# A change to a kernel

A Trainium2 kernel in raw Bass. Each change is traced through the code before it is run; then its result is given, and at the end why.

## The inputs

The reference program's inputs, by name, type and shape:

~~~text
x: float32 [6250, 256]
src: int32 [100000]
dst: int32 [100000]
edge_attr_4: float32 [100000, 4]
edge_attr_8: float32 [100000, 8]
node_vec1: float32 [6250, 1]
L0_gnn_W_gc: float32 [256, 256]
L0_gnn_b_gc: float32 [256]
L0_gnn_W_res: float32 [256, 256]
L0_gnn_b_res: float32 [256]
L0_gnn_Wg: float32 [256, 64]
L0_gnn_bg: float32 [64]
L0_gnn_w1: float32 [64, 256, 512]
L0_gnn_b1: float32 [64, 512]
L0_gnn_w2: float32 [64, 512, 256]
L0_gnn_b2: float32 [64, 256]
L0_gnn_gamma: float32 [256]
L0_gnn_beta: float32 [256]
L1_gnn_w_neigh: float32 [256, 256]
L1_gnn_w_self: float32 [256, 256]
L1_gnn_b_self: float32 [256]
L2_gnn_W_conv: float32 [256, 128]
L2_gnn_b_conv: float32 [128]
L2_gnn_W_lin: float32 [128, 256]
L2_gnn_b_lin: float32 [256]
L3_gnn_sc_w0: float32 [64, 64]
L3_gnn_sc_w1: float32 [64, 64]
L3_gnn_lin1_w0: float32 [64, 64]
L3_gnn_lin1_w1: float32 [64, 64]
L3_gnn_fc_w1: float32 [8, 64]
L3_gnn_fc_w2: float32 [64, 256]
L3_gnn_lin2_w00: float32 [64, 64]
L3_gnn_lin2_w01: float32 [64, 64]
L3_gnn_lin2_w10: float32 [64, 64]
L3_gnn_lin2_w11: float32 [64, 64]
~~~

## The kernel

This version passes the check below. Parts that the changes do not touch are left out, as marked.

~~~python
from contextlib import ExitStack
import numpy as np
import concourse.bass as bass
from concourse import mybir
F32 = mybir.dt.float32
I32 = mybir.dt.int32
U32 = mybir.dt.uint32
BF16 = mybir.dt.bfloat16
ALU = mybir.AluOpType
ACT = mybir.ActivationFunctionType
AX_X = mybir.AxisListType.X
ds = bass.ds
N = 6250
E = 100000
D = 256
P = 125
T = N // P
Q = 128
# ... lines 19 to 27 left out
X_EXP = 64
# ... lines 29 to 32 left out
MUL = 64
# ... lines 34 to 38 left out
    def __init__(self, eng, sem, base=0):
        self.eng, self.sem, self.base, self.n = eng, sem, base, 0
# ... lines 41 to 44 left out
def for_tiles(eng, count, body, ahead=(), ring=2, turns=False):
    def call(f, t, b, turn):
        f(t, b, turn if turns else is_zero(turn))
    def step(t, b, turn, last_b):
        for lead, f in ahead:
            if last_b is None or last_b + lead < ring:
                call(f, t + lead, (b + lead) % ring, turn + (b + lead) // ring)
        call(body, t, b, turn)
    for lead in sorted({k for k, _ in ahead}, reverse=True):
        for k, f in ahead:
            if k == lead:
                for t in range(k):
                    call(f, t, t % ring, 0)
    for t in range(ring):
        step(t, t, 0, None)
    if count > 2 * ring:
        with eng.Fori(1, count // ring - 1) as i:
            for b in range(ring):
# ... lines 63 to 68 stand in the diff
        skip_runtime_bounds_check_because="the table of windows is clamped to these bounds where it is written")[1]
def is_zero(turn):
    return isinstance(turn, int) and turn == 0
def carry_wait(eng, sem):
    eng.sem_inc(sem, 1)
def dram(nc, name, shape, dt=F32):
    return nc.dram_tensor(name, shape, dt, kind="Internal").ap()
def bc(ap, axis, shape):
    return ap.unsqueeze(axis).broadcast_to(shape)
class Net:
    def __init__(self, nc, ctx, a):
        self.nc, self.a = nc, a
        def sb(name, shape, dt=F32):
            return ctx.enter_context(nc.sbuf_tensor(name, shape, dt))
        self.x = sb("x_res", [P, T, D])
        self.acc_full = sb("acc", [Q, T * 2 * D])
        self.acc = self.acc_full[0:P, :]
# ... lines 86 to 99 left out
        self.ones = sb("ones", [Q, Q])
# ... lines 101 to 103 left out
        self.ra = sb("ra", [P, T])
        self.rb = sb("rb", [P, T])
        self.root_out = sb("root_out", [P, T])
        self.root_in = sb("root_in", [P, T])
        self.root_loop = sb("root_loop", [P, T])
        self.mean_in = sb("mean_in", [P, T])
        self.rc = sb("rc", [P, T])
        self.rstd = sb("rstd", [P, T])
        self.nmr = sb("nmr", [P, T])
        self.eps = sb("eps", [Q, 1])
        self.bank = [ctx.enter_context(nc.psum_tensor(f"bank{i}", [Q, 512], F32)) for i in range(8)]
# ... lines 115 to 119 left out
class Phase:
    def __init__(self, net, name):
        self.net, self.nc, self.name = net, net.nc, name
# ... lines 123 to 131 left out
    def sb(self, name, shape, dt=F32):
        return self.ctx.enter_context(self.nc.sbuf_tensor(f"{self.name}_{name}", shape, dt))
    def sem(self, name):
        sem = self.nc.alloc_semaphore(f"{self.name}_{name}")
        self.net.used.append(sem)
        return sem
# ... lines 138 to 163 left out
def prepare(net, buf):
    a = net.a
    COLS = 8
    with net.phase("prep") as ph:
# ... lines 168 to 181 left out
        CLEAR = 18
        zero, s_clear = ph.sb("zero", [Q, CLEAR * D]), ph.sem("clear")
# ... lines 184 to 186 left out
        below, count = net.below, ph.sb("count", [P, T])
# ... lines 188 to 195 left out
        s_const, s_x, s_ids = ph.sem("const"), ph.sem("x"), [ph.sem("src"), ph.sem("dst")]
# ... lines 197 to 199 left out
        s_past, s_sum, s_copies, s_zero = ph.sem("past"), ph.sem("sum"), ph.sem("copies"), ph.sem("zero")
# ... lines 201 to 337 left out
def group_edges(net):
# ... lines 339 to 348 left out
    with net.phase("group") as ph:
        count, offset, junk = ph.sb("count", [P, T]), ph.sb("offset", [P, T]), ph.sb("junk", [P, T])
        to = [ph.sb(f"to{b}", [P, 1], I32) for b in (0, 1)]
        rec = [(ph.sb(f"ids{b}", [P, 2], I32), ph.sb(f"attr{b}", [P, 4]), ph.sb(f"scal{b}", [P, 8])) for b in (0, 1)]
        rows = [ph.sb(f"rows{b}", [P, 8]) for b in (0, 1)]
        cols = [ph.sb(f"cols{b}", [8, P]) for b in (0, 1)]
        s_step, s_count, s_offset, s_place = ph.sem("step"), ph.sem("count"), ph.sem("offset"), ph.sem("place")
        s_rec, s_to, s_sent = [ph.sem("rec0"), ph.sem("rec1")], ph.sem("to"), [ph.sem("sent0"), ph.sem("sent1")]
        s_idle, s_grouped, s_rows = ph.sem("idle"), ph.sem("grouped"), [ph.sem("rows0"), ph.sem("rows1")]
        s_turned, s_flat, s_stored = ph.sem("turned"), ph.sem("flat"), [ph.sem("stored0"), ph.sem("stored1")]
        def unordered(eng):
            return eng.If(eng.value_load(net.flag[0:1, 0:1], min_val=0, max_val=E) > 0)
        with ph.block() as block:
            @block.vector
            def _(dve):
                with unordered(dve):
# ... lines 365 to 380 left out
                    def stage(t, b, first):
                        if not first:
                            dve.wait_ge(s_sent[b], (t - b) * 24)
                        dve.tensor_copy(to[b][:, :], place[:, ds(t, 1)]).then_inc(s_to, 1)
                    for_tiles(dve, EC, stage)
                    def copy(t, b, first):
                        dve.wait_ge(s_turned, t + 1)
                        if not first:
                            dve.wait_ge(s_stored[b], (t - b) * 8)
                        dve.tensor_copy(cols[b][:, :], net.bank[b][0:8, 0:P]).then_inc(s_flat, 1)
                    for_tiles(dve, EC, copy)
            @block.tensor
            def _(pe):
                with unordered(pe):
                    pe.wait_ge(s_count, 1)
                    pe.matmul(net.bank[0][0:P, 0:T], net.tri[0:P, 0:P], count[:, :], start=True, stop=False,
                              skip_group_check=True)
                    pe.matmul(net.bank[0][0:P, 1:T], net.ones[0:P, 0:P], net.below[:, 0:T - 1], start=False, stop=True,
                              skip_group_check=True).then_inc(s_offset, 1)
                    def turn(t, b, first):
                        pe.wait_ge(s_rows[b], (t - b) * 8 + 16)
                        if not first:
                            pe.wait_ge(s_flat, t - 1)
                        pe.transpose(net.bank[b][0:8, 0:P], rows[b][:, :], net.ident[0:P, 0:P]).then_inc(s_turned, 1)
                    for_tiles(pe, EC, turn)
            @block.sync
            def _(sp):
                with unordered(sp):
                    def load(t, b, first):
# ... lines 410 to 436 left out
            def _(act):
                with unordered(act):
                    def store(t, b, first):
                        act.wait_ge(s_flat, t + 1)
                        act.dma_start(net.scal_t[:, ds(P * t, P)], cols[b][:, :]).then_inc(s_stored[b], 16)
                    for_tiles(act, EC, store)
                    for b in (0, 1):
                        act.wait_ge(s_stored[b], 8 * EC)
def load_windows(net):
    with net.phase("windows") as ph:
# ... lines 447 to 449 left out
        s_got, s_flat, s_turned = ph.sem("got"), ph.sem("flat"), ph.sem("turned")
        of_src, of_dst = net.bank[0:2], net.bank[2:4]
        with ph.block() as block:
# ... lines 453 to 459 left out
            def _(dve):
# ... lines 461 to 465 left out
                dve.wait_ge(s_turned, 2 * GROUPS_W)
# ... lines 467 to 471 left out
            def _(pe):
                for g in range(GROUPS_W):
                    pe.wait_ge(s_flat, 2 * g + 2)
                    k, c = divmod(g, GROUPS_W // 2)
                    for of, to in ((src[g], of_src[k]), (dst[g], of_dst[k])):
                        pe.transpose(to[:, WG * c:WG * (c + 1)], of[:, :], net.ident[0:WG, 0:WG]).then_inc(s_turned, 1)
def node_row(view, t):
    return view[:, ds(t, 1), :].rearrange("p a d -> p (a d)")
STORE = 5
HOT_W = 126
def tiles_of(table, first):
    return table[ds(P * first, P * STORE), :].rearrange("(t p) d -> p t d", p=P)
def aggregate(net, tag, table, degrees=False, split=False, root=None, shift=None):
    sums = D + 1 if degrees else D
    acc = net.acc_view(D)
    GROUPS = 4
    PER = WPI // GROUPS
    AHEAD = 12
    HOTS, HOT_AHEAD = 8, 6
    BANKS = 4
    with net.phase(tag) as ph:
        msg = [ph.sb(f"msg{r}", [Q, sums]) for r in range(WPI)]
        hot = [ph.sb(f"hot{r}", [Q, HOT_W]) for r in range(HOTS)]
        idx = [ph.sb(f"idx{g}", [Q, PER], I32) for g in range(GROUPS)]
# ... lines 496 to 508 stand in the diff
            shift_cols = ph.sb("shift_cols", [Q, P])
        loads = 1 + len(root[1]) if root else 3 if shift else 0
        if split:
            whole = ph.sb("whole", [Q, SPLIT])
            parts = [ph.sb(f"part{k}", [Q, SPLIT], BF16) for k in range(3)]
            s_whole, s_parts, s_split = ph.sem("whole"), ph.sem("parts"), ph.sem("split")
            flat_in = net.scal_t.rearrange("k n -> (k n)").rearrange("(p c) -> p c", p=Q)
            flat_out = [net.scal_parts[k].rearrange("k n -> (k n)").rearrange("(p c) -> p c", p=Q) for k in range(3)]
# ... lines 517 to 519 left out
        with ph.block() as block:
            @block.gpsimd
            def _(pool):
                if degrees:
                    for r in range(WPI):
                        pool.memset(msg[r][:, D:sums], 1.0).then_inc(s_ones, 1)
                def body(i, tile, last):
                    for g in range(GROUPS):
                        pool.wait_ge(s_idx, GROUPS * i + g + 1)
                        carry_wait(pool, s_idle)
                        for r in range(PER):
                            pool.indirect_dma_start(
                                out=msg[PER * g + r][:, 0:D], out_offset=None, in_=table[:, :],
# ... lines 533 to 536 left out
            def _(dve):
                def stage(i, r):
                    if r % PER == 0:
                        dve.wait_ge(s_sum, WPI * i + r + PER)
                        dve.tensor_copy(idx[r // PER][:, :].bitcast(F32),
                                        net.src_w[:, ds(WPI * i + r, PER)].bitcast(F32)).then_inc(s_idx, 1)
# ... lines 543 to 545 left out
                def add(i, w, tile):
                    dve.wait_ge(s_sum, WPI * i + w + 1 + WPI)
                    dve.wait_ge(s_add, WPI * i + w + BANKS)
                    row, bank = node_row(acc, tile), net.bank[w % BANKS]
                    if degrees:
                        count = net.deg_in[:, ds(tile, 1)]
                        dve.tensor_tensor(count, count, bank[0:P, D:D + 1], ALU.add)
                    dve.tensor_tensor(row, row, bank[0:P, 0:D], ALU.add).then_inc(s_add, 1)
# ... lines 554 to 564 left out
                def body(i, tile, last):
                    tiles = load_values(dve, net.win_tab[0:1, ds(WPI * i, WPI)], T - 1)
                    for w in range(WPI):
# ... lines 568 to 578 left out
                        if w == 11 and tile and root and to_x:
                            dve.wait_ge(s_root, i + 1)
                            row = node_row(net.x, i)
                            dve.tensor_tensor(row, row, side[0:P, 0:D], ALU.add).then_inc(s_rooted, 1)
                        if w == 11 and tile and shift:
                            row = node_row(net.x, i)
# ... lines 585 to 589 left out
                dve.sem_inc(s_add, BANKS)
                if degrees:
                    dve.memset(net.deg_in[:, :], 0.0).then_inc(s_const, 1)
                    dve.wait_ge(s_const, 1)
                if shift:
                    dve.wait_ge(s_ones, 16 * loads)
                    dve.tensor_scalar(shift_cols[:, :], net.ones[:, 0:P], shift_c[:, :], None, ALU.mult).then_inc(s_const, 1)
                    dve.wait_ge(s_root, 1)
                iterations(dve, body)
            @block.tensor
            def _(pe):
                pe.sem_inc(s_sum, WPI)
                if degrees:
                    pe.wait_ge(s_ones, WPI + 16 * loads)
                else:
                    pe.wait_ge(s_ones, 16 * loads)
                if shift:
                    pe.wait_ge(s_const, 1)
                    pe.matmul(side[0:P, 0:D], shift_cols[:, :], shift_w[:, :], start=True, stop=False)
                    pe.matmul(side[0:P, 0:D], net.ones[0:1, 0:P], shift_b[:, :], start=False, stop=True).then_inc(s_root, 1)
                def body(i, tile, last):
                    for w in range(WPI):
                        pe.wait_ge(s_hot, WPI * i + w + 1)
                        pe.wait_ge(s_add, WPI * i + w + 1)
                        pe.wait_ge(s_msg[w], 16 * i + 16)
# ... lines 615 to 640 stand in the diff
                            act.dma_start(flat_out[k][:, ds(SPLIT * i, SPLIT)], parts[k][:, :]).then_inc(s_parts, 16)
                if root or split:
                    iterations(act, body)
                if split:
                    act.wait_ge(s_parts, 48 * STEPS + 48)
            @block.sync
            def _(sp):
                if root:
                    sp.dma_start(root_w[:, :, :], in_chunks(weights)).then_inc(s_ones, 16)
                    for k, b in enumerate(biases):
                        sp.dma_start(root_b[k:k + 1, :], b.unsqueeze(0)).then_inc(s_ones, 16)
                if shift:
                    sp.dma_start(shift_c[:, :], conv_b.unsqueeze(1)).then_inc(s_ones, 16)
                    sp.dma_start(shift_w[:, :], lin_w).then_inc(s_ones, 16)
                    sp.dma_start(shift_b[:, :], lin_b.unsqueeze(0)).then_inc(s_ones, 16)
                if split:
                    sp.sem_inc(s_split, 5)
                    sp.sem_inc(s_parts, 48)
                    with sp.Fori(0, STEPS) as i:
                        sp.wait_ge(s_split, 5 * i + 5)
                        sp.dma_start(whole[:, :], flat_in[:, ds(SPLIT * i, SPLIT)]).then_inc(s_whole, 16)
def node_cols(net, t):
    return net.acc_full[:, T * D:2 * T * D].rearrange("p (t d) -> p t d", d=D)[:, ds(t, 1), 0:2 * P].rearrange(
# ... lines 664 to 675 stand in the diff
        s_w, s_made, s_w_ready = ph.sem("w"), ph.sem("made"), ph.sem("w_ready")
# ... lines 677 to 798 stand in the diff
        cols = [ph.sb(f"cols{b}", [Q, chunks, P]) for b in (0, 1)]
        turned, product = net.bank[0:2], net.bank[2:4]
        s_w, s_staged, s_turned, s_copied = ph.sem("w"), ph.sem("staged"), ph.sem("turned"), ph.sem("copied")
        s_product, s_finished, s_step = ph.sem("product"), ph.sem("finished"), ph.sem("step")
        s_stored, s_before = [ph.sem("stored0"), ph.sem("stored1")], ph.sem("before")
        loads = load(None, ph, None)
        with ph.block() as block:
            @block.sync
            def _(sp):
                load(sp, ph, s_w)
                if store:
                    def body(g, b, first):
                        sp.wait_ge(s_finished, STORE * g + STORE)
                        sp.dma_start(tiles_of(store[0], STORE * g), store[1][b][:, :, :]).then_inc(s_stored[b], 16)
                    for_tiles(sp, T // STORE, body)
                    for b in (0, 1):
                        sp.wait_ge(s_stored[b], 16 * (T // STORE // 2))
            @block.scalar
            def _(act):
                def body(t, b, first):
                    if before:
                        act.wait_ge(s_before, t + 1)
                    if not first:
                        act.wait_ge(s_turned, t - 1)
                    stage(act, t, rows[b]).then_inc(s_staged, 1)
                for_tiles(act, T, body)
            @block.tensor
            def _(pe):
                def turn(t, b, first):
                    pe.wait_ge(s_staged, t + 1)
                    for c in range(chunks):
                        mm = pe.transpose(turned[b][:, c * P:(c + 1) * P], rows[b][:, c * Q:(c + 1) * Q],
                                          net.ident[0:P, 0:P])
                    mm.then_inc(s_turned, 1)
                def body(t, b, first):
                    pe.wait_ge(s_copied, t + 1)
                    if not first:
                        pe.wait_ge(s_finished, t - 1)
                    products(pe, cols[b], product[b]).then_inc(s_product, 1)
# ... lines 838 to 840 left out
            def _(dve):
                def copy(t, b, turn):
                    dve.wait_ge(s_turned, t + 1)
                    to, of = cols[b % 2][:, :, :].rearrange("p c n -> p (c n)"), turned[b % 2][:, 0:chunks * P]
                    if "bias" in net.got:
                        ins = dve.tensor_scalar(to, of, net.got["bias"][:, :], None, ALU.add)
                    else:
                        ins = dve.tensor_copy(to, of)
                    ins.then_inc(s_copied, 1)
                def body(t, b, turn):
                    dve.wait_ge(s_product, t + 1)
                    if store and b % STORE == 0 and not is_zero(turn):
                        dve.wait_ge(s_stored[b // STORE], 16 * turn)
                    step = Chain(dve, s_step, t * steps)
                    row = store[1][b // STORE][:, b % STORE, :] if store else None
                    finish(dve, step, t, row, product[b % 2]).then_inc(s_finished, 1)
                    assert step.n == steps
# ... lines 858 to 860 left out
                for_tiles(dve, T, body, ahead=((4, prior), (1, copy)) if before else ((1, copy),), ring=2 * STORE,
                          turns=True)
def loader(*items):
    def load(sp, ph, sem):
# ... lines 865 to 869 left out
        for name, _, pairs in items:
# ... lines 871 to 880 left out
def experts(net, buf, outb):
    nc, a = net.nc, net.a
    xm = net.acc_view(D)
    with ExitStack() as ctx:
        def sb(name, shape, dt=F32):
            return ctx.enter_context(nc.sbuf_tensor(f"moe_{name}", shape, dt))
# ... lines 887 to 901 left out
        def stage(act, t, rows):
            return act.activation(rows[:, :], node_row(xm, t), ACT.Copy)
        def products(pe, cols, po):
            for c in (0, 1):
                mm = pe.matmul(po[0:P, 0:X_EXP], cols[:, c, :], net.got["wg"][:, c, :], start=(c == 0), stop=(c == 1))
            return mm
# ... lines 908 to 919 left out
            before = ph.sb("before", [P, T, X_EXP])
# ... lines 921 to 927 left out
            s_rows, s_diff, s_exp, s_zero = ph.sem("rows"), ph.sem("diff"), ph.sem("exp"), ph.sem("zero")
# ... lines 929 to 1020 left out
            s_idle = ph.sem("idle")
            s_row, s_to, s_sent = ph.sem("row"), ph.sem("to"), [ph.sem("sent0"), ph.sem("sent1")]
# ... lines 1023 to 1025 left out
                    def body(t, b, first):
                        if not first:
                            act.wait_ge(s_sent[b], (t - b) * 16)
                        act.activation(row[b][:, :], node_row(xm, t), ACT.Copy).then_inc(s_row, 1)
# ... lines 1030 to 1032 left out
                    def body(t, b, first):
                        if not first:
                            dve.wait_ge(s_sent[b], (t - b) * 16)
                        dve.tensor_copy(to[b][:, :].bitcast(F32), node_row(put, t).bitcast(F32)).then_inc(s_to, 1)
# ... lines 1037 to 1051 left out
        with net.phase("ffn") as ph:
            R = RING = 6
            KD, KH = D // Q, HID // Q
# ... lines 1055 to 1060 left out
            ones = ph.sb("ones", [3, Q], BF16)
# ... lines 1062 to 1069 left out
            s_turned, s_copied, s_hidden, s_gelu = ph.sem("turned"), ph.sem("copied"), ph.sem("hidden"), ph.sem("gelu")
            s_product, s_res, s_stored = ph.sem("product"), ph.sem("res"), [ph.sem("st0"), ph.sem("st1")]
# ... lines 1072 to 1087 left out
                    def body(t, b, turn):
                        e = pool.value_load(exp_tab[0:1, ds(t, 1)], min_val=0, max_val=X_EXP - 1)
                        r = b % R
                        if not is_zero(turn):
                            pool.wait_ge(s_product, t - R + 1)
                        pool.dma_start(rows[r][:, :], buf[ds(Q * t, Q), :]).then_inc(s_in[r], 16)
                        pool.dma_start(b2[r][:, :], net.b2_parts[:, ds(e, 1), :].rearrange("k e d -> k (e d)")).then_inc(s_in[r], 16)
# ... lines 1095 to 1149 left out
                    def copy(t, b, turn):
                        dve.wait_ge(s_turned, t + 1)
                        if not (is_zero(turn) and b < 2):
                            dve.wait_ge(s_hidden, t - 1)
                        dve.tensor_copy(cols[b % 2][:, :, :].rearrange("p c n -> p (c n)"),
                                        turned[b % 2][:, 0:D]).then_inc(s_copied, 1)
                    def body(t, b, turn):
                        dve.wait_ge(s_product, t + 1)
                        if not (is_zero(turn) and b < 2):
                            dve.wait_ge(s_stored[b % 2], 8 * (t - b % 2))
                        dve.tensor_copy(res[b % 2][:, :], product[b % 2][:, 0:D]).then_inc(s_res, 1)
                    for_tiles(dve, MT, body, ahead=((2, copy),), ring=RING, turns=True)
        with net.phase("take") as ph:
            R = 5
            got = [[ph.sb(f"got{b}{k}", [P, D]) for k in (0, 1)] for b in range(R)]
            of = [ph.sb(f"of{b}", [P, 2], I32) for b in range(R)]
            s_idle = ph.sem("idle")
            s_of, s_got, s_y, s_step = ph.sem("of"), [ph.sem(f"got{b}") for b in range(R)], ph.sem("y"), ph.sem("step")
# ... lines 1168 to 1185 left out
                    def body(t, b, turn):
                        dve.wait_ge(s_got[b], 32 * turn + 32)
                        step = Chain(dve, s_step, t)
                        y = node_row(xm, t)
                        step(dve.scalar_tensor_tensor(y, got[b][0][:, :], gate[:, ds(t, 1), 0], y, ALU.mult, ALU.add))
                        dve.scalar_tensor_tensor(y, got[b][1][:, :], gate[:, ds(t, 1), 1], y,
                                                 ALU.mult, ALU.add).then_inc(s_y, 1)
# ... lines 1193 to 1195 left out
                    def body(t, b, turn):
                        pe.wait_ge(s_y, t + 1)
                        pe.matmul(net.bank[0][0:P, 0:D], net.ones[0:P, 0:P], node_row(xm, t),
                                  start=is_zero(t), stop=is_zero(t - (T - 1)))
# ... lines 1200 to 1207 left out
        mean, scale = ph.sb("mean", [P, D]), ph.sb("scale", [P, D])
        gamma, beta = ph.sb("gamma", [P, D]), ph.sb("beta", [P, D])
        s_w, s_all, s_step, s_yc, s_sq = ph.sem("w"), ph.sem("all"), ph.sem("step"), ph.sem("yc"), ph.sem("sq")
        s_var, s_root, s_beta = ph.sem("var"), ph.sem("root"), ph.sem("beta")
# ... lines 1212 to 1256 left out
def tensor_product_edges(net, table):
    a = net.a
    acc = net.acc_view(2 * D)
    R = 8
    with net.phase("tp") as ph:
# ... lines 1262 to 1274 left out
        s_idx, s_src, s_idle = ph.sem("idx"), [ph.sem(f"src{r}") for r in range(R)], ph.sem("idle")
# ... lines 1276 to 1282 left out
        with ph.block() as block:
            @block.sync
            def _(sp):
# ... lines 1286 to 1289 left out
                for k in range(3):
                    for m in range(3):
                        row = 8 * (3 * k + m)
# ... lines 1293 to 1306 left out
                def body(w, b, first):
                    if b % 2 == 0:
                        pool.wait_ge(s_idx, w + 2)
                        carry_wait(pool, s_idle)
                    pool.indirect_dma_start(
                        out=src[b][:, :], out_offset=None, in_=table[:, :],
                        in_offset=bass.IndirectOffsetOnAxis(ap=idx[b // 2][:, b % 2:b % 2 + 1], axis=0)).then_inc(s_src[b], 16)
# ... lines 1314 to 1321 left out
                def body(w, b, first):
                    act.wait_ge(s_hot, w + 1)
                    act.wait_ge(s_attr[b], 4 * (w - b) + 32)
                    if not fresh(first, b, 4):
                        act.wait_ge(s_sum, w - 3)
                    for c in range(4):
                        ins = act.activation(hots[b % 4][:, c, :], hot[b][:, :], ACT.Copy, scale=attr[b][:, c:c + 1])
                    ins.then_inc(s_hots, 1)
                for_tiles(act, WINDOWS, body, ahead=((2, hidden),), ring=R)
            @block.tensor
            def _(pe):
# ... lines 1333 to 1343 left out
                def body(w, b, first):
# ... lines 1345 to 1351 left out
                    for c in range(3):
                        mm = pe.matmul(out[:, 4 + c:8:3 - c, :], h[:, 1 + c, :], m[:, 4:6 + c:1 + c, :],
# ... lines 1354 to 1360 left out
            def _(dve):
                dve.wait_ge(s_fc, 16 * 5)
                split_parts(Chain(dve, s_fc1), dve, [part[:, :] for part in fc1_parts], fc1[:, :])
                dve.tensor_scalar(fc2[:, 0:3, :], fc2[:, 0:3, :], 1.679 * MUL ** -0.5, None, ALU.mult).then_inc(s_fcs, 1)
                dve.tensor_scalar(fc2[:, 3, :], fc2[:, 3, :], 1.679 * MUL ** -0.5 * 3 ** -0.5, None, ALU.mult).then_inc(s_fcs, 1)
                def stage(w, b, first):
# ... lines 1367 to 1374 left out
                def add(w, tile, bank, very_first):
                    dve.wait_ge(s_sum, w + 1)
                    if not very_first:
                        dve.wait_ge(s_add, w)
                    row = node_row(acc, tile)
                    dve.tensor_tensor(row, row, bank[0:P, :], ALU.add).then_inc(s_add, 1)
                def body(w, b, first):
# ... lines 1382 to 1388 left out
                    dve.tensor_tensor(m[:, 0:8:4, :], wv[:, 0:2, :], sv[:, 0:1, :].broadcast_to([Q, 2, MUL]), ALU.mult)
                    quad = m.rearrange("p (g k) n -> p g k n", g=2)[:, :, 1:4, :]
                    dve.tensor_tensor(quad, bc(wv[:, 2:4, :], 2, [Q, 2, 3, MUL]),
                                      bc(sv[:, 1:4, :], 1, [Q, 2, 3, MUL]), ALU.mult).then_inc(s_msg, 1)
# ... lines 1393 to 1397 left out
                for_tiles(dve, WINDOWS, body, ahead=((4, stage),), ring=R)
# ... lines 1399 to 1401 left out
def gnn_kernel(nc, a, out):
    with ExitStack() as ctx:
        net = Net(nc, ctx, a)
        table0, table1 = dram(nc, "table0", [N, D]), dram(nc, "table1", [N, D])
        table2, table3 = dram(nc, "table2", [N, D]), dram(nc, "table3", [N, D])
        buf, outb = dram(nc, "token_rows", [TOK_ROWS, D]), dram(nc, "expert_rows", [TOK_ROWS, D])
        prepare(net, buf)
        group_edges(net)
        load_windows(net)
        acc512 = net.acc_view(2 * D)
        sums, rest = net.acc[:, 0:T * D], net.acc[:, T * D:2 * T * D]
        def relu_norm(act, t, rows):
            return act.activation(rows[:, :], node_row(net.x, t), ACT.Relu, bias=net.nmr[:, ds(t, 1)],
                                  scale=net.rstd[:, ds(t, 1)])
        def two_products(pe, cols, po):
# ... lines 1417 to 1439 stand in the diff
                mm = pe.matmul(made[:, c * D:(c + 1) * D], net.got["conv_t"][:, c * Q:(c + 1) * Q], net.got["lin"][:, :],
                               start=(c == 0), stop=True, skip_group_check=True)
            return mm
        table_stage(net, "tab2", table2, loader(
# ... lines 1444 to 1450 stand in the diff
        def stage3(act, t, rows):
            relu_norm3 = dict(bias=net.nmr[:, ds(t, 1)], scale=net.rstd[:, ds(t, 1)])
            xr = node_row(net.x, t)
            act.activation(rows[:, 0:MUL], xr[:, 0:MUL], ACT.Relu, **relu_norm3)
            return act.activation(rows[:, MUL:D].rearrange("p (c u) -> p c u", c=3),
                                  xr[:, MUL:D].rearrange(parts, c=3), ACT.Relu, **relu_norm3)
        def products3(pe, cols, po):
            w = net.got["w"]
            for c in (0, 1):
                of = cols[:, c * P:(c + 1) * P]
                pe.matmul(po[0:P, c * Q:(c + 1) * Q], of, w[:, c, :], start=(c == 0), stop=True, skip_group_check=True)
# ... lines 1462 to 1469 stand in the diff
            x1 = xr[:, MUL:D].rearrange(parts, c=3)
# ... lines 1471 to 1478 stand in the diff
            def stage4(act, t, rows):
                of = node_row(acc512, t).rearrange("p (b u) -> p b u", u=MUL)
                to = rows[:, :].rearrange("p (b u) -> p b u", u=MUL)
                act.activation(to[:, 0, :], of[:, 0, :], ACT.Copy)
                act.activation(to[:, 1, :], of[:, 7, :], ACT.Copy)
                act.activation(to[:, 2:8:2, :], of[:, 4:7, :], ACT.Copy)
                return act.activation(to[:, 3:8:2, :], of[:, 1:4, :], ACT.Copy)
            def products4(pe, cols, po):
                w = net.got["w"]
                for c in range(4):
                    mm = pe.matmul(po[0:P, c * MUL:(c + 1) * MUL], cols[:, c, :], w[:, min(c, 1), :], start=(c == 0),
                                   stop=True, skip_group_check=True)
                return mm
            def finish4(dve, step, t, row, po):
                xr = node_row(net.x, t)
                sc = net.rc[:, ds(t, 1)]
                dve.scalar_tensor_tensor(row[:, 0:MUL], po[0:P, 0:MUL], sc, xr[:, 0:MUL], ALU.mult, ALU.add)
                return dve.scalar_tensor_tensor(row[:, MUL:D].rearrange(parts, c=3),
                                                po[0:P, MUL:D].rearrange("p (c u) -> p c u", c=3), sc,
                                                xr[:, MUL:D].rearrange(parts, c=3), ALU.mult, ALU.add)
            node_stage(net, "node4", 4, loader(("w", [Q, 2, MUL], lambda w: [
                (w[MUL * h:MUL * (h + 1), k, :], a["L3_gnn_lin2_w" + n][:, :])
                for k, h, n in ((0, 0, "00"), (0, 1, "01"), (1, 0, "10"), (1, 1, "11"))])),
                stage4, products4, finish4, steps=0, store=(out, out4))
def root_of_degree(net, tag, degree, wanted):
    with net.phase(tag) as ph:
        s_clip, s_root, s_step = ph.sem("clip"), ph.sem("root"), ph.sem("step")
        roots = [to for to, _, rooted in wanted if rooted]
        with ph.block() as block:
            @block.vector
            def _(dve):
# ... lines 1510 to 1512 left out
                dve.wait_ge(s_root, len(roots))
# ... lines 1514 to 1516 left out
            def _(act):
                act.wait_ge(s_clip, len(wanted))
                for to in roots:
                    act.activation(to[:, :], to[:, :], ACT.Sqrt).then_inc(s_root, 1)
def load_node_attr(net):
    inv_mul = MUL ** -0.5
    c_s, c_x = float(np.sin(np.pi / 8)), float(np.cos(np.pi / 8))
    with net.phase("attr") as ph:
        s_w, s_t = ph.sem("w"), ph.sem("t")
        rows = ph.sb("rows", [T, P])
        with ph.block() as block:
            @block.sync
            def _(sp):
                sp.dma_start(rows[:, :], net.a["node_vec1"].rearrange("(t p) k -> t (p k)", p=P)).then_inc(s_w, 16)
# ... lines 1531 to 1576 left out
~~~

## The check

Each version is built for the chip and then run in the instruction-level simulator with its race detector on. The run must end, and the outputs must be finite and agree with the reference within bounds. A version can fail by a data race, a semaphore race, a deadlock, NaN or inf, wrong values, a read of memory that it has not written, or a refusal by the build. The simulator fills memory that was never written with NaN and refuses most reads of bytes that still belong to an earlier tile.

## Change 1, to the kernel above

~~~diff
--- before.py
+++ after.py
@@ -63,6 +63,12 @@
                 step(ring * i + b, b, i, None)
     for b in range(ring):
         step(count - ring + b, b, count // ring - 1, b)
+def staggered(count, *steps):
+    most = max(lead for lead, _ in steps)
+    for at in range(-most, count):
+        for lead, f in steps:
+            if 0 <= at + lead < count:
+                f(at + lead)
 def load_values(eng, row, most):
     return eng.bass.values_load_multi_w_load_instructions(
         row, engines=[eng.engine], min_val=0, max_val=most,
@@ -496,13 +502,11 @@
         s_idx, s_idle = ph.sem("idx"), ph.sem("idle")
         s_msg = [ph.sem(f"msg{r}") for r in range(WPI)]
         s_hot, s_sum, s_add = ph.sem("hot"), ph.sem("sum"), ph.sem("add")
-        s_ones, s_const, s_taken, s_root, s_rooted = (ph.sem("ones"), ph.sem("const"), ph.sem("taken"), ph.sem("root"),
-                                                      ph.sem("rooted"))
+        s_ones, s_const, s_root, s_rooted = ph.sem("ones"), ph.sem("const"), ph.sem("root"), ph.sem("rooted")
         side = net.bank[BANKS]
         if root:
             weights, biases, to_x = root
             root_w, root_b = ph.sb("root_w", [Q, 2, D]), ph.sb("root_b", [len(biases), D])
-            root_cols = ph.sb("root_cols", [Q, 2 * P])
         if shift:
             conv_b, lin_w, lin_b = shift
             shift_c, shift_w, shift_b = ph.sb("shift_c", [Q, 1]), ph.sb("shift_w", [Q, D]), ph.sb("shift_b", [1, D])
@@ -615,26 +619,20 @@
                         pe.matmul(net.bank[w % BANKS][0:P, 0:sums], hot[w % HOTS][:, 0:P], msg[w][:, :],
                                   start=True, stop=True).then_inc(s_sum, 1)
                         if w == 5 and tile and root:
-                            pe.wait_ge(s_taken, i + 1)
-                            pe.wait_ge(s_rooted, i + 1)
+                            if i:
+                                pe.wait_ge(s_rooted, i)
                             for c in (0, 1):
-                                pe.matmul(side[0:P, 0:D], root_cols[:, c * P:(c + 1) * P], root_w[:, c, :],
+                                pe.matmul(side[0:P, 0:D], node_cols(net, i)[:, c * P:(c + 1) * P], root_w[:, c, :],
                                           start=(c == 0), stop=False)
                             pe.matmul(side[0:P, 0:D], net.ones[0:len(biases), 0:P], root_b[:, :],
                                       start=False, stop=True).then_inc(s_root, 1)
                 iterations(pe, body)
             @block.scalar
             def _(act):
-                if root:
-                    act.sem_inc(s_rooted, 1)
                 def body(i, tile, last):
-                    if root and tile:
-                        act.wait_ge(s_rooted, i + 1)
-                        act.activation(root_cols[:, :], node_cols(net, i), ACT.Copy).then_inc(s_taken, 1)
-                        if not to_x:
-                            act.wait_ge(s_root, i + 1)
-                            carry_wait(act, s_idle)
-                            act.activation(node_root(net, i), side[0:P, 0:D], ACT.Copy).then_inc(s_rooted, 1)
+                    if root and tile and not to_x:
+                        act.wait_ge(s_root, i + 1)
+                        act.activation(node_root(net, i), side[0:P, 0:D], ACT.Copy).then_inc(s_rooted, 1)
                     if split:
                         act.wait_ge(s_split, 5 * i + 10)
                         for k in range(3):
@@ -664,12 +662,12 @@
         "p a n -> p (a n)")
 def node_root(net, t):
     return node_row(net.acc[:, T * D:2 * T * D].rearrange("p (t d) -> p t d", d=D), t)
-def table_stage(net, tag, table, load, stage, products, emit, make_w=None, by=None, keep=True, clear=None,
-                clear_sums=False, init=False):
+def table_stage(net, tag, table, load, stage, products, scale, make_w=None, by=None, keep=True, clear=None,
+                clear_sums=False, init=False, after=None):
     RING = 2 * STORE
     with net.phase(tag) as ph:
-        rows = [ph.sb(f"rows{b}", [P, D]) for b in (0, 1)]
-        cols = [ph.sb(f"cols{b}", [Q, 2 * P]) for b in (0, 1)]
+        rows = [ph.sb(f"rows{b}", [P, D]) for b in range(STORE)]
+        ring = [ph.sb(f"cols{b}", [Q, 2 * P]) for b in range(STORE if not keep else 0)]
         out = [ph.sb(f"out{b}", [P, STORE, D]) for b in (0, 1)]
         stats, mv, nothing = ph.sb("stats", [P, RING, 6]), ph.sb("mv", [P, RING, 2]), ph.sb("nothing", [P, D])
         turned, product, made = net.bank[0:2], net.bank[2:4], net.bank[4]
@@ -677,122 +675,123 @@
         s_updated, s_stat, s_aggr, s_root, s_recip, s_norm = (ph.sem("updated"), ph.sem("stat"), ph.sem("aggr"), ph.sem("root"),
                                                               ph.sem("recip"), ph.sem("norm"))
         s_staged, s_turned, s_copied = ph.sem("staged"), ph.sem("turned"), ph.sem("copied")
-        s_product, s_emitted, s_init = ph.sem("product"), ph.sem("emitted"), ph.sem("init")
-        s_stored, s_clear, s_kept = [ph.sem("stored0"), ph.sem("stored1")], ph.sem("clear"), ph.sem("kept")
-        s_zero, s_idle = ph.sem("zero"), ph.sem("idle")
+        s_product, s_emitted, s_init, s_after = ph.sem("product"), ph.sem("emitted"), ph.sem("init"), ph.sem("after")
+        s_stored, s_clear, s_zero = [ph.sem("stored0"), ph.sem("stored1")], ph.sem("clear"), ph.sem("zero")
         loads = load(None, ph, None)
         acc = net.acc_view(D)
-        def whole_group(t, turn, b):
-            return 2 * turn + b // STORE + 1
+        def cols(t):
+            return node_cols(net, t) if keep else ring[t % STORE][:, :]
+        def slot(t):
+            return out[t // STORE % 2][:, t % STORE, :]
         def group(table_2d, t):
-            return table_2d[:, ds(t - (STORE - 1), STORE)]
+            return table_2d[:, t - (STORE - 1):t + 1]
+        def last_of_group(t):
+            return t % STORE == STORE - 1
         with ph.block() as block:
             @block.sync
             def _(sp):
                 load(sp, ph, s_w)
-                def body(g, b, first):
+                for g in range(T // STORE):
                     sp.wait_ge(s_emitted, STORE * g + STORE)
-                    sp.dma_start(tiles_of(table, STORE * g), out[b][:, :, :]).then_inc(s_stored[b], 16)
-                for_tiles(sp, T // STORE, body)
+                    sp.dma_start(tiles_of(table, STORE * g), out[g % 2][:, :, :]).then_inc(s_stored[g % 2], 16)
                 for b in (0, 1):
                     sp.wait_ge(s_stored[b], 16 * (T // STORE // 2))
             @block.gpsimd
             def _(pool):
                 if clear is not None:
                     pool.memset(clear, 0.0).then_inc(s_clear, 1)
-                if keep:
-                    def kept(t, b, turn):
-                        pool.wait_ge(s_copied, t + 1)
-                        pool.tensor_copy(node_cols(net, t), cols[b % 2][:, :]).then_inc(s_kept, 1)
-                    for_tiles(pool, T, kept, ring=RING, turns=True)
                 if clear_sums:
                     pool.memset(nothing[:, :], 0.0).then_inc(s_zero, 1)
                     pool.wait_ge(s_zero, 1)
-                    def wipe(t, b, turn):
+                    for t in range(T):
                         pool.wait_ge(s_updated, t + 1)
                         pool.tensor_copy(node_row(acc, t), nothing[:, :]).then_inc(s_clear, 1)
-                    for_tiles(pool, T, wipe, ring=RING, turns=True)
                 if init:
-                    def first_sum(t, b, turn):
+                    for t in range(T):
                         pool.wait_ge(s_emitted, t + 1)
-                        pool.tensor_copy(node_row(acc, t), out[b // STORE][:, b % STORE, :]).then_inc(s_init, 1)
-                    for_tiles(pool, T, first_sum, ring=RING, turns=True)
+                        pool.tensor_copy(node_row(acc, t), slot(t)).then_inc(s_init, 1)
             @block.scalar
             def _(act):
-                def root(t, b, turn):
-                    if b % STORE == STORE - 1:
+                def root(t):
+                    if last_of_group(t):
                         act.wait_ge(s_aggr, t + 1)
-                        act.activation(group(net.rstd, t), mv[:, b - STORE + 1:b + 1, 1], ACT.Sqrt,
+                        act.activation(group(net.rstd, t), mv[:, (t - STORE + 1) % RING:t % RING + 1, 1], ACT.Sqrt,
                                        bias=net.eps[0:P, :]).then_inc(s_root, 1)
-                def relu(t, b, turn):
-                    if b % STORE == 0:
-                        act.wait_ge(s_norm, t + STORE)
-                    if not (is_zero(turn) and b < 2):
-                        act.wait_ge(s_turned, t - 1)
-                    stage(act, t, rows[b % 2]).then_inc(s_staged, 1)
-                def copy(t, b, turn):
+                def relu(t):
+                    if t % STORE == 0:
+                        act.wait_ge(s_norm, t // STORE + 1)
+                    if t >= STORE:
+                        act.wait_ge(s_turned, t - STORE + 1)
+                    stage(act, t, rows[t % STORE]).then_inc(s_staged, 1)
+                def copy(t):
                     act.wait_ge(s_turned, t + 1)
-                    if not (is_zero(turn) and b < 2):
-                        act.wait_ge(s_product, t - 1)
-                        if keep:
-                            act.wait_ge(s_kept, t - 1)
-                    act.activation(cols[b % 2][:, :], turned[b % 2][:, 0:2 * P], ACT.Copy).then_inc(s_copied, 1)
+                    if not keep and t >= STORE:
+                        act.wait_ge(s_product, t - STORE + 1)
+                    act.activation(cols(t), turned[t % 2][:, 0:2 * P], ACT.Copy).then_inc(s_copied, 1)
+                def emit(t):
+                    act.wait_ge(s_product, t + 1)
+                    if t >= RING and t % STORE == 0:
+                        act.wait_ge(s_stored[t // STORE % 2], 16 * (t // RING))
+                    if t >= RING and init:
+                        act.wait_ge(s_init, t - RING + 1)
+                    act.activation(slot(t), product[t % 2][0:P, 0:D], ACT.Copy,
+                                   scale=1.0 if scale is None else scale[:, t:t + 1]).then_inc(s_emitted, 1)
                 if make_w:
                     act.wait_ge(s_made, 1)
                     act.activation(net.got["w"][:, :, :].rearrange("p c n -> p (c n)"), made[:, :], ACT.Copy).then_inc(s_w_ready, 1)
-                for_tiles(act, T, copy, ahead=((8, root), (2, relu)), ring=RING, turns=True)
+                staggered(T, (9, root), (5, relu), (2, copy), (0, emit))
             @block.tensor
             def _(pe):
-                def turn(t, b, turn):
+                def turn(t):
                     pe.wait_ge(s_staged, t + 1)
-                    if not (is_zero(turn) and b < 2):
+                    if t >= 2:
                         pe.wait_ge(s_copied, t - 1)
                     for c in (0, 1):
-                        mm = pe.transpose(turned[b % 2][:, c * P:(c + 1) * P], rows[b % 2][:, c * Q:(c + 1) * Q],
+                        mm = pe.transpose(turned[t % 2][:, c * P:(c + 1) * P], rows[t % STORE][:, c * Q:(c + 1) * Q],
                                           net.ident[0:P, 0:P])
                     mm.then_inc(s_turned, 1)
-                def body(t, b, turn):
+                def body(t):
                     pe.wait_ge(s_copied, t + 1)
-                    if not (is_zero(turn) and b < 2):
+                    if t >= 2:
                         pe.wait_ge(s_emitted, t - 1)
-                    products(pe, cols[b % 2], product[b % 2]).then_inc(s_product, 1)
+                        if after:
+                            pe.wait_ge(s_after, t - 1)
+                    products(pe, cols(t), product[t % 2]).then_inc(s_product, 1)
                 pe.wait_ge(s_w, 16 * loads)
                 if make_w:
                     make_w(pe, made).then_inc(s_made, 1)
                     pe.wait_ge(s_w_ready, 1)
-                for_tiles(pe, T, body, ahead=((1, turn),), ring=RING, turns=True)
+                staggered(T, (2, turn), (0, body))
             @block.vector
             def _(dve):
-                def change(t, b, turn):
+                def change(t):
                     row = node_row(net.x, t)
-                    dve.scalar_tensor_tensor(row, node_row(acc, t), by[:, ds(t, 1)], row,
-                                             ALU.mult, ALU.add).then_inc(s_updated, 1)
-                def measure(t, b, turn):
+                    dve.scalar_tensor_tensor(row, node_row(acc, t), by[:, t:t + 1], row, ALU.mult, ALU.add).then_inc(s_updated, 1)
+                def measure(t):
                     if by is not None:
                         dve.wait_ge(s_updated, t + 1)
-                        carry_wait(dve, s_idle)
-                    dve.bn_stats(stats[:, b, :], node_row(net.x, t)).then_inc(s_stat, 1)
-                def gather(t, b, turn):
+                    dve.bn_stats(stats[:, t % RING, :], node_row(net.x, t)).then_inc(s_stat, 1)
+                def gather(t):
                     dve.wait_ge(s_stat, t + 1)
-                    carry_wait(dve, s_idle)
-                    dve.bn_aggr(mv[:, b, :], stats[:, b, :]).then_inc(s_aggr, 1)
-                def norm(t, b, turn):
-                    if b % STORE == STORE - 1:
-                        dve.wait_ge(s_root, whole_group(t, turn, b))
+                    dve.bn_aggr(mv[:, t % RING, :], stats[:, t % RING, :]).then_inc(s_aggr, 1)
+                def norm(t):
+                    if last_of_group(t):
+                        g = t // STORE + 1
+                        dve.wait_ge(s_root, g)
                         rstd, nmr = group(net.rstd, t), group(net.nmr, t)
                         dve.reciprocal(rstd, rstd).then_inc(s_recip, 1)
-                        dve.wait_ge(s_recip, whole_group(t, turn, b))
-                        dve.scalar_tensor_tensor(nmr, mv[:, b - STORE + 1:b + 1, 0], -1.0, rstd, ALU.mult,
-                                                 ALU.mult).then_inc(s_norm, STORE)
-                def body(t, b, turn):
+                        dve.wait_ge(s_recip, g)
+                        dve.scalar_tensor_tensor(nmr, mv[:, (t - STORE + 1) % RING:t % RING + 1, 0], -1.0, rstd, ALU.mult,
+                                                 ALU.mult).then_inc(s_norm, 1)
+                def add(t):
                     dve.wait_ge(s_product, t + 1)
-                    if b % STORE == 0 and not is_zero(turn):
-                        dve.wait_ge(s_stored[b // STORE], 16 * turn)
-                    if init and not is_zero(turn):
-                        dve.wait_ge(s_init, t - (RING - 1))
-                    emit(dve, t, out[b // STORE][:, b % STORE, :], product[b % 2]).then_inc(s_emitted, 1)
-                ahead = ((9, measure), (8, gather), (6, norm))
-                for_tiles(dve, T, body, ahead=((10, change),) + ahead if by is not None else ahead, ring=RING, turns=True)
+                    after(dve, t, product[t % 2]).then_inc(s_after, 1)
+                steps = ((14, measure), (13, gather), (11, norm))
+                if by is not None:
+                    steps = ((15, change),) + steps
+                if after:
+                    steps += ((0, add),)
+                staggered(T, *steps)
 def node_stage(net, tag, chunks, load, stage, products, finish, steps=0, store=None, before=None):
     with net.phase(tag) as ph:
         rows = [ph.sb(f"rows{b}", [P, chunks * Q]) for b in (0, 1)]
@@ -1417,23 +1416,17 @@
             for c in (0, 1):
                 mm = pe.matmul(po[0:P, 0:D], cols[:, c * P:(c + 1) * P], net.got["w"][:, c, :], start=(c == 0), stop=(c == 1))
             return mm
-        def scaled_by(scale):
-            def emit(dve, t, row, po):
-                return dve.tensor_scalar(row, po[0:P, 0:D], scale[:, ds(t, 1)], None, ALU.mult)
-            return emit
-        def as_it_is(dve, t, row, po):
-            return dve.tensor_copy(row, po[0:P, 0:D])
         def whole_w(of):
             return loader(("w", [Q, 2, D], lambda w: [(w[:, :, :], in_chunks(of))]))
         root_of_degree(net, "out_root", net.deg_out, ((net.root_out, ALU.max, True),))
-        table_stage(net, "tab0", table0, whole_w(a["L0_gnn_W_gc"]), relu_norm, two_products, scaled_by(net.root_out), clear=sums)
+        table_stage(net, "tab0", table0, whole_w(a["L0_gnn_W_gc"]), relu_norm, two_products, net.root_out, clear=sums)
         aggregate(net, "agg0", table0, degrees=True,
                   root=(a["L0_gnn_W_res"], (a["L0_gnn_b_gc"], a["L0_gnn_b_res"]), False))
         root_of_degree(net, "in_root", net.deg_in, ((net.root_in, ALU.max, True), (net.mean_in, ALU.max, False),
                                                     (net.root_loop, ALU.add, True)))
         experts(net, buf, outb)
         batch_norm(net)
-        table_stage(net, "tab1", table1, whole_w(a["L1_w_neigh_t"]), relu_norm, two_products, as_it_is, clear=sums)
+        table_stage(net, "tab1", table1, whole_w(a["L1_w_neigh_t"]), relu_norm, two_products, None, clear=sums)
         aggregate(net, "agg1", table1, split=True, root=(a["L1_w_self_t"], (a["L1_gnn_b_self"],), True))
         def conv_then_lin(pe, made):
             for c in (0, 1):
@@ -1444,7 +1437,7 @@
             ("w", [Q, 2, D], lambda w: []),
             ("conv_t", [Q, D], lambda w: [(w[:, :], a["L2_W_conv_t"][:, :])]),
             ("lin", [Q, D], lambda w: [(w[:, :], a["L2_gnn_W_lin"][:, :])])),
-            relu_norm, two_products, scaled_by(net.root_loop), make_w=conv_then_lin, by=net.mean_in, keep=False, init=True)
+            relu_norm, two_products, net.root_loop, make_w=conv_then_lin, by=net.mean_in, keep=False, init=True)
         aggregate(net, "agg2", table2, shift=(a["L2_gnn_b_conv"], a["L2_gnn_W_lin"], a["L2_gnn_b_lin"]))
         load_node_attr(net)
         parts = "p (u c) -> p c u"
@@ -1462,8 +1455,7 @@
                 mm = pe.matmul(po[0:P, D + c * Q:D + (c + 1) * Q], of, w[:, 2 + c, :], start=False,
                                stop=True, skip_group_check=True)
             return mm
-        def emit3(dve, t, row, po):
-            dve.tensor_scalar(row, po[0:P, 0:D], net.ra[:, ds(t, 1)], None, ALU.mult)
+        def add3(dve, t, po):
             xr = node_row(net.x, t)
             dve.scalar_tensor_tensor(xr[:, 0:MUL], po[0:P, D:D + MUL], net.rb[:, ds(t, 1)], xr[:, 0:MUL],
                                      ALU.mult, ALU.add)
@@ -1471,8 +1463,8 @@
             return dve.scalar_tensor_tensor(x1, po[0:P, D + MUL:2 * D].rearrange("p (c u) -> p c u", c=3),
                                             net.rb[:, ds(t, 1)], x1, ALU.mult, ALU.add)
         table_stage(net, "tab3", table3, loader(("w", [Q, 4, Q], lambda w: [
-            (w[:, k, :], a["L3_w_pairs"][k]) for k in range(4)])), stage3, products3, emit3, by=net.root_loop, keep=False,
-            clear=rest, clear_sums=True)
+            (w[:, k, :], a["L3_w_pairs"][k]) for k in range(4)])), stage3, products3, net.ra, by=net.root_loop, keep=False,
+            clear=rest, clear_sums=True, after=add3)
         tensor_product_edges(net, table3)
         with ExitStack() as c4:
             out4 = [c4.enter_context(nc.sbuf_tensor(f"out4_{b}", [P, STORE, D], F32)) for b in (0, 1)]
~~~

### Trace

1. The diff, hunk by hunk.
- `staggered`: a new unrolled Python loop. At each `at` it calls `f(at + lead)` in the order given.
- `aggregate` setup: `s_taken` and `root_cols` are removed.
- `aggregate` PE and ACT: the root matmul takes `node_cols(net, i)` as stationary operand. The wait becomes `if i: wait_ge(s_rooted, i)`. ACT loses the copy, the pre-increment and a `carry_wait`.
- `table_stage`: `rows` has 5 slots. `cols(t)` is `node_cols` or a 5-slot `ring`. The Pool `kept` copy and `s_kept` are removed. `emit` moves from DVE to ACT. `s_norm` counts 1 per group. `s_after` is new. All leads change. `turned` (banks 0, 1) and `product` (banks 2, 3) stay.
- `gnn_kernel`: `scale` replaces `emit`. `emit3` becomes `add3` on DVE, passed as `after` in tab3.

2. `node_cols(net, i)` in `aggregate`. The old code copied it into `root_cols` first, and the matmul now reads it with `ds(i, 1)`. If `i` is a loop register, `if i:` and a register-addressed stationary operand are both in question. `iterations` is left out, so the printed lines do not settle this. The Trainium skill does not say whether such an operand is legal.

3. `aggregate` order, with `i` taken as an integer. The PE write of `side` at trip i waits for `s_rooted >= i`. Without the pre-increment, that means the reads of trips 0..i-1 are done: none at trip 0, one at trip 1, 49 at trip 49.
- With `not to_x`, ACT writes `node_root(net, i)` over the bytes of `node_cols(net, i)` after `s_root >= i + 1`. That increment sits on the last matmul of the group.
- The Trainium skill, "TensorE: Matmul & The Clock Gate", states that matmuls start and end in program order. The reads of those columns are therefore finished.
- With `to_x`, DVE waits for `s_root >= i + 1` and increments `s_rooted`, which gives the same count.

4. Writers of `cols(t)`. With `keep` (tab0, tab1), ACT `copy` writes `acc_full[:, T*D + 256t : +250]` on 128 partitions, and each tile has its own bytes. `clear=sums` covers only `0:T*D`, which is disjoint. PE reads after `s_copied >= t + 1`.
- With `keep=False`, `ring[t % 5]` is rewritten at t = 5 after `s_product >= 1` and at t = 49 after 45, so product t-5 is done.
- `rows[t % 5]` is rewritten after `s_turned >= t - 4`, which covers the transposes of t-5.
- `turned[t % 2]` is rewritten after `s_copied >= t - 1`.

5. Can the queues block each other? At step `at`, ACT issues root(at+9), relu(at+5), copy(at+2), emit(at). PE issues turn(at+2), body(at).
- copy(at+2) needs turn(at+2). That needs relu(at+2), three ACT steps earlier, and copy(at), two steps earlier.
- emit(at) needs body(at). That needs copy(at) and emit(at-2), both earlier.
- relu(at+5) needs turn(at), and turn(at) needs only earlier ACT steps.
- root(4) runs at ACT at = -5 and needs gather(4), at DVE at = -9. norm(4) at DVE at = -7 waits for root(4). relu(0), in the same ACT step after root(4), waits for `s_norm >= 1`.
- In tab3, norm(t) at DVE step t-11 follows add(t-12). add(t-12) needs copy(t-12), at ACT step t-14. relu(t-4) at ACT step t-9 waits for norm(t), so the chain points backwards.
- body(t) waits for add(t-2), which follows norm(t+9) at most. root(t+9) is at ACT step t, ahead of emit(t), and is preceded by copy(t+1) at step t-1. copy(t+1) needs turn(t+1), which PE issues before body(t-1).
- body(t-1) needs add(t-3), which follows norm(t+8) at most. root(t+8) is at step t-1, preceded by emit(t-2), which needs body(t-2). No cycle forms.

6. `stats` and `mv`, 10 slots each. gather(10) rewrites `mv[:, 0]` at DVE at = -3. Its readers are root(4) and norm(4). norm(4) at at = -7 waited for `s_root >= 1`, and its own read comes ahead of measure(10) on the same queue, whose increment gather(10) waits for (`s_stat >= 11`). gather(19) at at = 6 reuses slot 9, read by norm(9) at at = -2, and waits for measure(19) in the same way. The slice `(t-4) % 10 : t % 10 + 1` is 0:5 for t = 4 and 5:10 for t = 9 and t = 49. `s_norm >= t // 5 + 1` matches one increment per group, 10 in all.

7. `out` slots. emit(10) waits for `s_stored[0] >= 16` (group 0), and emit(45) waits for `s_stored[1] >= 64` (groups 1, 3, 5, 7). One DMA per semaphore is in flight, because group g+2 needs `s_emitted`, which follows that wait. With `init`, emit(t) waits for `s_init >= t - 9`, the Pool read of slot t-10. The Pool write of `acc` row t follows emit(t), then relu, norm, measure and `s_updated >= t + 1`, so `change(t)` has read the row.

8. `product[t % 2]` in tab3. `products3` fills columns 0:256 and 256:512, which is 512 fp32 values or one whole 2 KiB bank. In the old `emit3`, DVE alone read both halves. Two engines now read it:
- ACT `emit`: `act.wait_ge(s_product, t + 1)`, then `act.activation(slot(t), product[t % 2][0:P, 0:D], ...)`.
- DVE `add`: `dve.wait_ge(s_product, t + 1)`, then `add3` reads `po[0:P, D:D + MUL]` and `po[0:P, D + MUL:2 * D]`.

Does anything order the two reads? For t = 0 both read bank 2, partitions 0 to 124, released by the same increment `s_product = 1`. `emit` waits on `s_product`, `s_stored` and `s_init` only. `add` waits on `s_product` only. `s_after` is waited on by PE alone, and `s_emitted` by PE, SP and Pool.

9. An indirect order of that pair. Before add(0), DVE last waits for `s_root >= 2` in norm(9). root(9) is the first instruction of ACT step 0, ahead of emit(0), so it says nothing about emit(0). Before emit(0), ACT waits for `s_norm >= 2` in relu(5), and norm(9) at at = -2 precedes add(0). Neither read is ordered behind the other. At t = 49 both again wait only for `s_product >= 50`.

The Trainium skill, "PSUM — Partial Sum Buffer", states that a ScalarE read and a VectorE read on one bank and quadrant collide even at disjoint columns, with an error and wrong data for the readers. All four quadrants are shared here. This is a PSUM bank conflict in tab3.

10. Remaining tab3 accesses. `add3` writes `x` row t after product t, which follows relu(t) through `s_staged` and `s_copied`. PE reuses the bank after both `s_emitted >= t - 1` and `s_after >= t - 1`. In tab0 to tab2 `after` is None, so ACT is the only reader of the product banks.

11. Weighing. Steps 3 to 7 and 10 close on quoted waits, and no wait cycle was found. Step 2 leaves a possible refusal at build, which would come first but rests on the omitted `iterations`. The fault shown by printed lines is the unordered pair of ACT and DVE reads of `product[t % 2]` in tab3, from tile 0 on. The forecast is a data race of the PSUM bank conflict kind.

Verdict before the run: it fails with a data race (chance of passing: 17 in 100).

### Result

The version failed with a data race.

~~~text
PsumBankConflict: PSUM bank conflict (core 0): Activation READ(bank2) and the earlier DVE READ(bank2) both use PSUM bank 2, partitions 0-31, and nothing orders them: the earlier instruction is DVE instruction #8482 and engine Activation is only synchronized with DVE instructions through #8474.
Prior Instruction I-65017 : DVE TensorScalarPtr out=[dt.float32@x_res_set+64:[[12800, 125], [1, 3], [3, 64]]] in=[dt.float32@bank2_set+320:[[512, 125], [1, 192]], dt.float32@rb_set:[[50, 125], [1, 1]], dt.float32@x_res_set+64:[[12800, 125], [1, 3], [3, 64]]] op0=AluOpType.mult reverse0=False op1=AluOpType.add reverse1=False apply_transpose=False is_tensor_scalar_addr=False is_scalar_tensor_tensor=True is_tensor_tensor_scan=False negate_second_output=False  update:S[tab3_after]++1
Current Instruction I-63982 : ACT Activation wait:S[tab3_product]>=1 out=[dt.float32@tab3_out0_set:[[1280, 125], [1, 256]]] in=[dt.float32@bank2_set:[[512, 125], [1, 256]], 0, dt.float32@ra_set:[[50, 125], [1, 1]], 0] func=ActivationFunctionType.Copy  update:S[tab3_emitted]++1
~~~

## Trying a fix

Steps 8 and 9 found it. The message's ACT READ(bank2), waiting on tab3_product >= 1, is emit(0); DVE #8482, reading from bank2_set+320, is add3(0)'s second instruction. Activation is synchronized only through #8474. A repair that orders each tile's pair must not close a wait cycle.

~~~diff
--- before.py
+++ after.py
@@ -786,4 +786,5 @@
                 def add(t):
                     dve.wait_ge(s_product, t + 1)
+                    dve.wait_ge(s_emitted, t + 1)
                     after(dve, t, product[t % 2]).then_inc(s_after, 1)
                 steps = ((14, measure), (13, gather), (11, norm))
~~~

Each add(t) now follows the completed ACT read of its bank, and body(t + 2) still waits for both readers. The new risk is a cycle: emit(t) sits in ACT step t, whose relu(t + 5) needs at most norm(t + 9), at DVE step t - 2, and body(t) needs add(t - 2). Both come before add(t). Phases after tab3 have not yet been shown to run, but they are little changed, so passing is likely. Chance of passing: 88 in 100.

The patched version passed the check.

The run confirms that the new wait orders the pair and closes no wait cycle; the patched version was not run on a chip. The patch cures the fault: the two reads of one tile no longer overlap, and each engine keeps its part of the work. The opposite wait, `emit` on `s_after`, would deadlock: add(3) follows norm(14) on DVE, which needs root(14), and ACT issues that after emit(3).

## Why change 1 failed

The rule comes from the PSUM page that step 9 names: two engines on one bank and quadrant at the same time collide, read against read and at disjoint columns too. Before the change `emit3` made both reads on DVE alone, which protected them. A chip can be harmed wherever the two reads overlap in time: that page reports status 1004 and wrong data for colliding readers (not run on a chip).

The trace in hindsight. The forecast was right, and steps 8 and 9, which decided it, hold.

Step 2 rested on the left-out `iterations` and stayed open. The result settles it: the build accepted `if i:` and `node_cols(net, i)` as matmul operand, and the patched version keeps both. Its pass also agrees with step 5 that no wait cycle forms.

To carry over. When a change moves one reader of a PSUM tile to another engine, list every remaining reader of that bank. Two engines that nothing orders, such as two released by the same increment, need separate banks, separate 32-partition quadrants or a wait between them, even when both only read and their columns are disjoint.
